# A change to a kernel

A Trainium2 kernel in Tile for eight cores. Each change is traced through the code before it is run; then its result is given, and at the end why.

## The inputs

From the reference program:

~~~python
kernel_name = 'mk_prb_d1_jaxref_r4_178fbd'
_drawn_inputs = setup_float32
def setup_float32(seed: int=0):
    np.random.seed(seed)
    _w = jnp.asarray
    def _L0_attn_setup():
        import jax, jax.numpy as jnp
        import numpy as np
        B, T, DM = (4, 512, 256)
        H, DK, DV = (16, 64, 64)
        key = jax.random.key(0)
        ks = jax.random.split(key, 6)
        s = 0.02
        x = jax.random.normal(ks[0], (B, T, DM), dtype=jnp.float32)
        Wq = jax.random.normal(ks[1], (H, DM, DK), dtype=jnp.float32) * s
        Wk = jax.random.normal(ks[2], (H, DM, DK), dtype=jnp.float32) * s
        Wv = jax.random.normal(ks[3], (H, DM, DV), dtype=jnp.float32) * s
        Wo = jax.random.normal(ks[4], (H * DV, DM), dtype=jnp.float32) * s
        bo = jnp.zeros((DM,), dtype=jnp.float32)
        return {'x': x, 'Wq': Wq, 'Wk': Wk, 'Wv': Wv, 'Wo': Wo, 'bo': bo}
    _L0_attn_in = _L0_attn_setup()
    def _L0_ffn_setup():
        import jax, jax.numpy as jnp
        import numpy as np
        B, S, D = (2, 512, 256)
        I = 128
        E = 16
        TOP_K = 2
        def _mlp(x, wg, wu, wd):
            return jnp.einsum('bsi,id->bsd', jax.nn.silu(x @ wg) * (x @ wu), wd)
        key = jax.random.key(0)
        ks = jax.random.split(key, 10)
        sc_d = 1.0 / np.sqrt(D)
        sc_i = 1.0 / np.sqrt(I)
        return {'x': jax.random.normal(ks[0], (B, S, D), dtype=jnp.float32), 'gate_w': jax.random.normal(ks[1], (D, E), dtype=jnp.float32) * sc_d, 'gate_b': jnp.zeros((E,), dtype=jnp.float32), 'shared_wg': jax.random.normal(ks[2], (D, I), dtype=jnp.float32) * sc_d, 'shared_wu': jax.random.normal(ks[3], (D, I), dtype=jnp.float32) * sc_d, 'shared_wd': jax.random.normal(ks[4], (I, D), dtype=jnp.float32) * sc_i, 'experts_wg': jax.random.normal(ks[5], (E, D, I), dtype=jnp.float32) * sc_d, 'experts_wu': jax.random.normal(ks[6], (E, D, I), dtype=jnp.float32) * sc_d, 'experts_wd': jax.random.normal(ks[7], (E, I, D), dtype=jnp.float32) * sc_i}
    _L0_ffn_in = _L0_ffn_setup()
    _d = {'L0_attn_x': _L0_attn_in['x'], 'L0_attn_Wq': _L0_attn_in['Wq'], 'L0_attn_Wk': _L0_attn_in['Wk'], 'L0_attn_Wv': _L0_attn_in['Wv'], 'L0_attn_Wo': _L0_attn_in['Wo'], 'L0_attn_bo': _L0_attn_in['bo'], 'L0_ffn_gate_w': _L0_ffn_in['gate_w'], 'L0_ffn_gate_b': _L0_ffn_in['gate_b'], 'L0_ffn_shared_wg': _L0_ffn_in['shared_wg'], 'L0_ffn_shared_wu': _L0_ffn_in['shared_wu'], 'L0_ffn_shared_wd': _L0_ffn_in['shared_wd'], 'L0_ffn_experts_wg': _L0_ffn_in['experts_wg'], 'L0_ffn_experts_wu': _L0_ffn_in['experts_wu'], 'L0_ffn_experts_wd': _L0_ffn_in['experts_wd']}
    _x0 = _d['L0_attn_x']
    _d['L0_attn_x'] = jax.random.normal(jax.random.fold_in(jax.random.key(0), 1), (16, 512, 256), dtype=_x0.dtype)
    del _x0
    return _d
def setup_float32(seed=0):
    import zlib
    import numpy as np
    out = dict(_drawn_inputs(seed))
    spreads = {'L0_attn_bo': (0.0, 0.379), 'L0_ffn_gate_b': (0.0, 0.1)}
    factors = {'L0_attn_Wq': 8.0, 'L0_attn_Wk': 8.0, 'L0_attn_Wv': 5.061, 'L0_attn_Wo': 5.084}
    for name, (base, spread) in spreads.items():
        noise = np.random.default_rng([zlib.crc32(name.encode()), seed]).standard_normal(out[name].shape)
        drawn = base * np.exp(spread * noise) if base else spread * noise
        out[name] = jnp.asarray(drawn.astype(out[name].dtype))
    for name, factor in factors.items():
        out[name] = (out[name] * factor).astype(out[name].dtype)
    return out
def setup_inputs():
    return {k: jnp.asarray(v).astype(jnp.bfloat16) for k, v in setup_float32(0).items()}
~~~

## The kernel

This version passes the check below.

~~~python
import contextlib
from concourse import bass, mybir
from concourse.libnrt import (
    PhysicalAddress,
    get_dma_mask_from_physical,
    logical_to_physical_core_id,
)
BF = mybir.dt.bfloat16
F32 = mybir.dt.float32
U32 = mybir.dt.uint32
I32 = mybir.dt.int32
ACTF = mybir.ActivationFunctionType
ALU = mybir.AluOpType
AX = mybir.AxisListType
ET = mybir.EngineType
_SH = ("core_a", "core_b", "hbm")
def input_shard_spec():
    return {"L0_attn_x": (_SH, None, None)}
def _mask_from(src_logical, dst_logical, node):
    s = logical_to_physical_core_id(src_logical, node, trn_type="TRN2")
    d = logical_to_physical_core_id(dst_logical, node, trn_type="TRN2")
    return get_dma_mask_from_physical(s, d), d
def kernel(tc, ins, outs):
    nc = tc.nc
    x_d = ins["L0_attn_x"]
    out_d = outs[0]
    pid = nc.sync.partition_id()
    NT = 8
    D = 256
    H = 16
    DK = 64
    E = 16
    I = 128
    NM = 32
    NP = 4
    with contextlib.ExitStack() as ctx:
        ent = ctx.enter_context
        const = ent(tc.sbuf_pool(name="const", bufs=1))
        big = ent(tc.sbuf_pool(name="big", bufs=1))
        wk = ent(tc.sbuf_pool(name="wk", bufs=2))
        ptp = ent(tc.sbuf_pool(name="ptp", bufs=4))
        ps_s = ent(tc.psum_pool(name="ps_s", bufs=2))
        ps_g = ent(tc.psum_pool(name="ps_g", bufs=2))
        ps_c = ent(tc.psum_pool(name="ps_c", bufs=2))
        scr_x = tc.dram_tile([NM * 128, D], BF, name="scr_x")
        scr_y = tc.dram_tile([NM * 128, D], BF, name="scr_y")
        x_sb = big.tile([128, NT, D], BF, name="x_sb")
        for b in range(2):
            nc.sync.dma_start(
                out=x_sb[:, 4 * b : 4 * b + 4, :],
                in_=x_d[b, :, :].rearrange("(j p) d -> p j d", p=128),
            )
        wq = big.tile([128, 2, H, DK], BF, name="wq")
        wkk = big.tile([128, 2, H, DK], BF, name="wkk")
        wv = big.tile([128, H, 2, DK], BF, name="wv")
        def wload(wt, nm, h0, h1):
            src = ins["L0_attn_" + nm][h0:h1, :, :].rearrange("h (p c) k -> p h c k", p=128)
            if nm == "Wv":
                nc.sync.dma_start(out=wt[:, h0:h1], in_=src)
            else:
                for c in range(2):
                    nc.sync.dma_start(out=wt[:, c, h0:h1], in_=src[:, :, c])
        wload(wkk, "Wk", 0, 8)
        wload(wq, "Wq", 0, 8)
        gw = const.tile([128, 2, E], BF, name="gw")
        nc.sync.dma_start(out=gw[:], in_=ins["L0_ffn_gate_w"][:, :].rearrange("(p c) e -> p c e", p=128))
        gb = const.tile([128, E], BF, name="gb")
        nc.sync.dma_start(out=gb[:], in_=ins["L0_ffn_gate_b"][None, :].to_broadcast([128, E]))
        wload(wv, "Wv", 0, 8)
        wload(wv, "Wv", 8, 16)
        wload(wkk, "Wk", 8, 16)
        wload(wq, "Wq", 8, 16)
        bo = const.tile([128, D], BF, name="bo")
        nc.sync.dma_start(out=bo[:], in_=ins["L0_attn_bo"][None, :].to_broadcast([128, D]))
        zt = const.tile([128, 2048], BF, name="zt")
        nc.gpsimd.memset(zt[:], 0.0)
        for g in range(4):
            nc.sync.dma_start(out=scr_x[g * 1024 : (g + 1) * 1024, :].rearrange("(p j) d -> p (j d)", p=128), in_=zt[:])
        wg = big.tile([128, E + 1, 2, I], BF, name="wg")
        wu = big.tile([128, E + 1, 2, I], BF, name="wu")
        wd = big.tile([128, E + 1, D], BF, name="wd")
        for h in range(2):
            es = slice(8 * h, 8 * h + 8)
            nc.sync.dma_start(out=wg[:, es], in_=ins["L0_ffn_experts_wg"][es, :, :].rearrange("e (p c) i -> p e c i", p=128))
            nc.sync.dma_start(out=wu[:, es], in_=ins["L0_ffn_experts_wu"][es, :, :].rearrange("e (p c) i -> p e c i", p=128))
        nc.sync.dma_start(out=wg[:, E], in_=ins["L0_ffn_shared_wg"][:, :].rearrange("(p c) i -> p c i", p=128))
        nc.sync.dma_start(out=wu[:, E], in_=ins["L0_ffn_shared_wu"][:, :].rearrange("(p c) i -> p c i", p=128))
        nc.sync.dma_start(out=wd[:, E], in_=ins["L0_ffn_shared_wd"][:, :])
        nc.sync.dma_start(out=wd[:, 0:E], in_=ins["L0_ffn_experts_wd"][:, :, :].rearrange("e i d -> i e d"))
        wo = big.tile([128, 8, D], BF, name="wo")
        nc.sync.dma_start(out=wo[:], in_=ins["L0_attn_Wo"][:, :].rearrange("(c p) d -> p c d", p=128))
        warm = const.tile([128, 1], F32, name="warm")
        nc.vector.memset(warm[:], 1.0)
        epst = const.tile([128, 1], F32, name="epst")
        nc.vector.memset(epst[:], 1e-5)
        nc.scalar.activation(warm[:], warm[:], ACTF.Sqrt)
        ident = const.tile([128, 128], BF, name="ident")
        nc.gpsimd.memset(ident[:], 0.0)
        nc.gpsimd.affine_select(out=ident[:], in_=ident[:], compare_op=ALU.not_equal, fill=1.0, base=0, pattern=[[-1, 128]], channel_multiplier=1)
        iota16 = const.tile([128, E], F32, name="iota16")
        nc.gpsimd.iota(iota16[:], pattern=[[1, E]], base=0, channel_multiplier=0, allow_small_or_imprecise_dtypes=True)
        kthr = const.tile([128, 8], F32, name="kthr")
        nc.gpsimd.iota(kthr[:], pattern=[[128, 8]], base=0, channel_multiplier=0, allow_small_or_imprecise_dtypes=True)
        iotam = const.tile([1, NM], F32, name="iotam")
        nc.gpsimd.iota(iotam[:], pattern=[[1, NM]], base=0, channel_multiplier=0, allow_small_or_imprecise_dtypes=True)
        ones = const.tile([128, 128], BF, name="ones")
        nc.gpsimd.memset(ones[:], 1.0)
        onef = const.tile([128, E], F32, name="onef")
        nc.gpsimd.memset(onef[:], 1.0)
        ltri = const.tile([128, 128], BF, name="ltri")
        nc.gpsimd.affine_select(out=ltri[:], in_=ones[:], compare_op=ALU.is_gt, fill=0.0, base=0, pattern=[[1, 128]], channel_multiplier=-1)
        vx = big.tile([128, NT, H, DK + 1], BF, name="vx")
        nc.gpsimd.memset(vx[:, :, :, DK : DK + 1], 1.0)
        st = const.tile([128, NT, 6], F32, name="st")
        mv = const.tile([128, NT, 2], F32, name="mv")
        rstd = const.tile([128, NT], F32, name="rstd")
        xn = big.tile([128, NT, D], BF, name="xn")
        xnT = big.tile([128, 2, NT * 128], BF, name="xnT")
        for b in range(2):
            for t in range(4 * b, 4 * b + 4):
                nc.vector.bn_stats(st[:, t, :], x_sb[:, t, :])
                nc.vector.bn_aggr(mv[:, t, :], st[:, t, :])
            sl = slice(4 * b, 4 * b + 4)
            nc.scalar.activation(rstd[:, sl], mv[:, sl, 1], ACTF.Sqrt, bias=epst[:])
            nc.vector.reciprocal(rstd[:, sl], rstd[:, sl])
            for t in range(4 * b, 4 * b + 4):
                nc.vector.tensor_scalar(xn[:, t, :], x_sb[:, t, :], mv[:, t, 0:1], rstd[:, t : t + 1], ALU.subtract, ALU.mult)
            for c in range(2):
                tp = ps_g.tile([128, 512], BF, name="tp", tag="g")
                for j in range(4):
                    nc.tensor.transpose(tp[:, j * 128 : (j + 1) * 128], xn[:, 4 * b + j, c::2], ident[:])
                nc.vector.tensor_copy(xnT[:, c, b * 512 : (b + 1) * 512], tp[:])
        nc.scalar.activation(warm[:], rstd[:, 4:5], ACTF.Exp)
        lg = ps_g.tile([128, NT, E], F32, name="lg", tag="g")
        for t in range(NT):
            for c in range(2):
                nc.tensor.matmul(lg[:, t, :], xnT[:, c, t * 128 : (t + 1) * 128], gw[:, c, :], start=(c == 0), stop=(c == 1))
        sg = const.tile([128, NT, E], F32, name="sg")
        nc.vector.tensor_tensor(sg[:], lg[:], gb[:].unsqueeze(1).to_broadcast([128, NT, E]), ALU.add)
        nc.scalar.activation(sg[:], sg[:], ACTF.Exp, scale=-1.0)
        nc.vector.tensor_scalar(sg[:], sg[:], 1.0, None, ALU.add)
        nc.vector.reciprocal(sg[:], sg[:])
        mx = const.tile([128, NT, 8], F32, name="mx")
        ix = const.tile([128, NT, 8], U32, name="ix")
        for t in range(NT):
            nc.vector.max(mx[:, t, :], sg[:, t, :])
            nc.vector.max_index(ix[:, t, :], mx[:, t, :], sg[:, t, :])
        ixf = const.tile([128, 2, NT], F32, name="ixf")
        nc.vector.tensor_copy(ixf[:].rearrange("p k t -> p t k"), ix[:, :, 0:2])
        sm = const.tile([128, NT], F32, name="sm")
        nc.vector.tensor_tensor(sm[:], mx[:, :, 0], mx[:, :, 1], ALU.add)
        nc.vector.reciprocal(sm[:], sm[:])
        wtop = const.tile([128, NT, 2], F32, name="wtop")
        nc.vector.tensor_tensor(wtop[:], mx[:, :, 0:2], sm[:].unsqueeze(2).to_broadcast([128, NT, 2]), ALU.mult)
        oh = const.tile([128, 2, NT, E], F32, name="oh")
        nc.vector.tensor_tensor(
            oh[:].rearrange("p k t e -> p (k t) e"),
            iota16[:].unsqueeze(1).to_broadcast([128, 2 * NT, E]),
            ixf[:].rearrange("p k t -> p (k t)").unsqueeze(2).to_broadcast([128, 2 * NT, E]),
            ALU.is_equal,
        )
        mm = const.tile([128, NT, E], BF, name="mm")
        nc.vector.tensor_tensor(mm[:], oh[:, 0], oh[:, 1], ALU.add)
        rk = ps_c.tile([128, NT + 1, E], F32, name="rk", tag="c")
        for t in range(NT):
            for u in range(t):
                nc.tensor.matmul(rk[:, t, :], ones[:], mm[:, u, :], start=(u == 0), stop=False)
            nc.tensor.matmul(rk[:, t, :], ltri[:], mm[:, t, :], start=(t == 0), stop=True)
        for u in range(NT):
            nc.tensor.matmul(rk[:, NT, :], ones[:], mm[:, u, :], start=(u == 0), stop=(u == NT - 1))
        ce = const.tile([128, E, 8], F32, name="ce")
        nc.vector.tensor_tensor(ce[:], rk[:, NT, :].unsqueeze(2).to_broadcast([128, E, 8]), kthr[:].unsqueeze(1).to_broadcast([128, E, 8]), ALU.is_gt)
        cnt = const.tile([128, E], F32, name="cnt")
        nc.vector.tensor_reduce(cnt[:], ce[:], axis=AX.X, op=ALU.add)
        endc = const.tile([128, E], F32, name="endc")
        nc.vector.tensor_tensor_scan(endc[:], onef[:], cnt[:], 0.0, ALU.mult, ALU.add)
        nc.vector.tensor_tensor(cnt[:], endc[:], cnt[:], ALU.subtract)
        posb = const.tile([128, NT, E], F32, name="posb")
        nc.vector.scalar_tensor_tensor(posb[:], cnt[:].unsqueeze(1).to_broadcast([128, NT, E]), 128.0, rk[:, 0:NT, :], ALU.mult, ALU.add)
        nc.vector.tensor_tensor(oh[:], oh[:], posb[:].unsqueeze(1).to_broadcast([128, 2, NT, E]), ALU.mult)
        slf = const.tile([128, 2, NT], F32, name="slf")
        nc.vector.tensor_reduce(slf[:], oh[:], axis=AX.X, op=ALU.add)
        slot = const.tile([128, 2, NT], U32, name="slot")
        nc.vector.tensor_copy(slot[:], slf[:])
        te = const.tile([1, NM, E], F32, name="te")
        nc.vector.tensor_tensor(te[:], endc[0:1, :].unsqueeze(1).to_broadcast([1, NM, E]), iotam[:].unsqueeze(2).to_broadcast([1, NM, E]), ALU.is_le)
        tef = const.tile([1, NM], F32, name="tef")
        nc.vector.tensor_reduce(tef[:], te[:], axis=AX.X, op=ALU.add)
        tei = const.tile([1, NM], I32, name="tei")
        nc.vector.tensor_scalar(tei[:], tef[:], float(E - 1), None, ALU.min)
        prev = []
        for t in range(NT):
            for k in range(2):
                i = nc.gpsimd.indirect_dma_start(
                    out=scr_x[:, :],
                    out_offset=bass.IndirectOffsetOnAxis(ap=slot[:, k, t : t + 1], axis=0),
                    in_=xn[:, t, :],
                    in_offset=None,
                )
                for q in prev:
                    tc.declare_no_dep(i.ins, q.ins, reason="rows of two scatters are distinct slots")
                prev.append(i)
        res = big.tile([128, NT, D], F32, name="res")
        for t in range(NT):
            nc.gpsimd.tensor_tensor(res[:, t, :], x_sb[:, t, :], xn[:, t, :], ALU.add)
            nc.gpsimd.tensor_tensor(res[:, t, :], res[:, t, :], bo[:], ALU.add)
        ctxT = big.tile([128, 8, NT * 128], BF, name="ctxT")
        osb = big.tile([128, NT, D], BF, name="osb")
        gath = big.tile([128, 8, NT, D], BF, name="gath")
        def vproj(b):
            for j in range(4):
                t = 4 * b + j
                for hf in range(2):
                    vp = ps_g.tile([128, 512], F32, name="vp", tag="g")
                    for c in range(2):
                        nc.tensor.matmul(vp[:], xnT[:, c, t * 128 : (t + 1) * 128], wv[:, hf * 8 : hf * 8 + 8, c, :], start=(c == 0), stop=(c == 1))
                    nc.scalar.copy(vx[:, t, hf * 8 : hf * 8 + 8, 0:DK], vp[:].rearrange("p (h k) -> p h k", k=DK))
        def qkproj(b, qd):
            bs = slice(b * 512, (b + 1) * 512)
            kT = wk.tile([128, 2, 512], BF, name="kT")
            qT = wk.tile([128, 2, 512], BF, name="qT")
            for k in range(2):
                p = 2 * qd + k
                for dst, w in ((kT, wkk), (qT, wq)):
                    pp = ps_g.tile([128, 512], F32, name="pp", tag="g")
                    for c in range(2):
                        nc.tensor.matmul(pp[:], w[:, c, 2 * p : 2 * p + 2, :], xnT[:, c, bs], start=(c == 0), stop=(c == 1))
                    if dst is kT:
                        nc.scalar.copy(dst[:, k, :], pp[:])
                    else:
                        nc.vector.tensor_copy(dst[:, k, :], pp[:])
            return kT, qT
        def scores(kT, qT, k, i, out_ap_of, q0):
            for hh in range(2):
                pr = slice(64 * hh, 64 * hh + 64)
                nc.tensor.matmul(out_ap_of(hh), kT[pr, k, i * 128 : (i + 1) * 128], qT[pr, k, q0:512])
        def mask(pt, o):
            nc.gpsimd.affine_select(out=pt[:, :, o : o + 128], in_=pt[:, :, o : o + 128], compare_op=ALU.is_ge, fill=0.0, base=0, pattern=[[0, 2], [1, 128]], channel_multiplier=-1)
        def sc_exp(kT, qT):
            pts = {}
            for k in range(2):
                sA = ps_s.tile([128, 2, 512], F32, name="sA", tag="s")
                scores(kT, qT, k, 0, lambda hh: sA[:, hh, :], 0)
                pA = ptp.tile([128, 2, 512], BF, name="pA")
                nc.scalar.activation(pA[:], sA[:], ACTF.Exp, scale=0.125)
                mask(pA, 0)
                sB = ps_s.tile([128, 2, 512], F32, name="sB", tag="s")
                scores(kT, qT, k, 1, lambda hh: sB[:, hh, 0:384], 128)
                scores(kT, qT, k, 3, lambda hh: sB[:, hh, 384:512], 384)
                pB = ptp.tile([128, 2, 512], BF, name="pB")
                nc.scalar.activation(pB[:], sB[:], ACTF.Exp, scale=0.125)
                for o in (0, 384):
                    mask(pB, o)
                pts[k, 0] = (pA, 0)
                pts[k, 1] = (pB, -128)
                pts[k, 3] = (pB, 0)
            sC = ps_s.tile([128, 2, 512], F32, name="sC", tag="s")
            for k in range(2):
                scores(kT, qT, k, 2, lambda hh: sC[:, hh, k * 256 : k * 256 + 256], 256)
            pC = ptp.tile([128, 2, 512], BF, name="pC")
            nc.scalar.activation(pC[:], sC[:], ACTF.Exp, scale=0.125)
            for o in (0, 256):
                mask(pC, o)
            pts[0, 2] = (pC, -256)
            pts[1, 2] = (pC, 0)
            return pts
        def pv(b, qd, pts):
            p0 = 2 * qd
            cs = wk.tile([128, 4, 4, DK], BF, name="cs")
            rc = wk.tile([128, 4, 4], F32, name="rc")
            for j in range(4):
                cp = ps_c.tile([128, 4, DK + 1], F32, name="cp", tag="c")
                for k in range(2):
                    for hh in range(2):
                        for i in range(j + 1):
                            pt, off = pts[k, i]
                            nc.tensor.matmul(
                                cp[:, 2 * k + hh, :],
                                pt[:, hh, off + j * 128 : off + (j + 1) * 128],
                                vx[:, 4 * b + i, 2 * (p0 + k) + hh, :],
                                start=(i == 0),
                                stop=(i == j),
                            )
                nc.vector.reciprocal(rc[:, j, :], cp[:, :, DK])
                nc.vector.tensor_tensor(cs[:, j], cp[:, :, 0:DK], rc[:, j, :].unsqueeze(2).to_broadcast([128, 4, DK]), ALU.mult)
            ct = ps_c.tile([128, 2, 4, 128], BF, name="ct", tag="c")
            for k in range(2):
                for j in range(4):
                    nc.tensor.transpose(ct[:, k, j, :], cs[:, j, 2 * k : 2 * k + 2, :], ident[:])
            nc.vector.tensor_copy(ctxT[:, p0 : p0 + 2, b * 512 : (b + 1) * 512], ct[:].rearrange("p k j q -> p k (j q)"))
        hTs = big.tile([128, NT * 128], BF, name="hTs")
        def glu(gp, up, dst):
            th = wk.tile([128, 512], F32, name="th")
            nc.scalar.activation(th[:], gp[:], ACTF.Tanh, scale=0.5)
            hg = wk.tile([128, 512], F32, name="hg")
            nc.vector.scalar_tensor_tensor(hg[:], th[:], 1.0, gp[:], ALU.add, ALU.mult)
            nc.vector.scalar_tensor_tensor(dst, hg[:], 0.5, up[:], ALU.mult, ALU.mult)
        def shared(b):
            bs = slice(b * 512, (b + 1) * 512)
            gp = ps_g.tile([128, 512], F32, name="gp", tag="g")
            for c in range(2):
                nc.tensor.matmul(gp[:], wg[:, E, c, :], xnT[:, c, bs], start=(c == 0), stop=(c == 1))
            up = ps_g.tile([128, 512], F32, name="up", tag="g")
            for c in range(2):
                nc.tensor.matmul(up[:], wu[:, E, c, :], xnT[:, c, bs], start=(c == 0), stop=(c == 1))
            glu(gp, up, hTs[:, bs])
        def moe_group(g):
            xe = wk.tile([128, 4, D], BF, name="xe", bufs=3)
            nc.sync.dma_start(out=xe[:], in_=scr_x[g * 512 : (g + 1) * 512, :].rearrange("(j p) d -> p j d", p=128))
            tp = ps_c.tile([128, 2, 512], BF, name="xt", tag="c")
            for c in range(2):
                for j in range(4):
                    nc.tensor.transpose(tp[:, c, j * 128 : (j + 1) * 128], xe[:, j, c::2], ident[:])
            xeT = wk.tile([128, 2, 512], BF, name="xeT")
            nc.vector.tensor_copy(xeT[:], tp[:])
            _, ev = nc.values_load_multi_w_load_instructions(
                tei[0:1, 4 * g : 4 * g + 4], engines=[ET.PE], min_val=0, max_val=E - 1,
                skip_runtime_bounds_check_because="a count of at most 16 clamped to 15 when written",
            )
            gp = ps_g.tile([128, 512], F32, name="gp", tag="g")
            up = ps_g.tile([128, 512], F32, name="up", tag="g")
            for w, ps in ((wg, gp), (wu, up)):
                for j in range(4):
                    js = slice(j * 128, (j + 1) * 128)
                    for c in range(2):
                        nc.tensor.matmul(ps[:, js], w[:, bass.ds(ev[j], 1), c, :], xeT[:, c, js], start=(c == 0), stop=(c == 1))
            hT = wk.tile([128, 512], BF, name="hT")
            glu(gp, up, hT[:])
            ysb = wk.tile([128, 4, D], BF, name="ysb")
            for m in range(2):
                yp = ps_c.tile([128, 2, D], F32, name="yp", tag="c")
                for u in range(2):
                    j = 2 * m + u
                    nc.tensor.matmul(yp[:, u, :], hT[:, j * 128 : (j + 1) * 128], wd[:, bass.ds(ev[j], 1), :])
                if m:
                    nc.vector.tensor_copy(ysb[:, 2 * m : 2 * m + 2, :], yp[:])
                else:
                    nc.scalar.copy(ysb[:, 2 * m : 2 * m + 2, :], yp[:])
            nc.sync.dma_start(out=scr_y[g * 512 : (g + 1) * 512, :].rearrange("(j p) d -> p j d", p=128), in_=ysb[:])
        def combine(b):
            for t in range(4 * b, 4 * b + 4):
                for k in range(2):
                    yg = wk.tile([128, D], BF, name="yg", bufs=8)
                    nc.gpsimd.indirect_dma_start(
                        out=yg[:],
                        out_offset=None,
                        in_=scr_y[:, :],
                        in_offset=bass.IndirectOffsetOnAxis(ap=slot[:, k, t : t + 1], axis=0),
                    )
                    nc.vector.scalar_tensor_tensor(res[:, t, :], yg[:], wtop[:, t, k : k + 1], res[:, t, :], ALU.mult, ALU.add)
        def outp(b):
            for j in range(4):
                t = 4 * b + j
                ts = slice(t * 128, (t + 1) * 128)
                op = ps_c.tile([128, D], F32, name="op", tag="c")
                nc.tensor.matmul(op[:], hTs[:, ts], wd[:, E, :], start=True, stop=False)
                for p in range(8):
                    nc.tensor.matmul(op[:], ctxT[:, p, ts], wo[:, p, :], start=False, stop=(p == 7))
                nc.vector.tensor_tensor(osb[:, t, :], op[:], res[:, t, :], ALU.add)
        def own_store(t0, n):
            b = t0 // 4
            j0 = t0 % 4
            dst = out_d[b, j0 * 128 : (j0 + n) * 128, :].rearrange("(j p) d -> p j d", p=128)
            nc.sync.dma_start(out=dst, in_=osb[:, t0 : t0 + n, :], cond=pid == 0, cond_hint=False)
        def send(cc, k):
            n = NT // NP
            sl = slice(k * n, (k + 1) * n)
            for arm in tc.SwitchCoreId([ET.Pool], n=256):
                rank = arm.logical % 8
                base = arm.logical - rank
                if rank:
                    mask, dphys = _mask_from(arm.logical, base, arm.node_id_4)
                    pa = PhysicalAddress.from_phys(dphys, node_id=arm.node_id_4)
                    cc.remote_dma(
                        gath[:, rank, sl, :],
                        osb[:, sl, :],
                        remote_sem=cc.sems[k],
                        pid=pa.pnc,
                        routing_id=pa.rid,
                        dma_engine_mask=mask,
                    )
                else:
                    if k == 0:
                        cc.wait_entry_barrier(synchronizes=[gath[:]])
                    tot = 0
                    for r in range(1, 8):
                        tot += bin(_mask_from(base + r, base, arm.node_id_4)[0]).count("1")
                    cc.wait_inc(cc.sems[k], tot, acquire=[gath[:, :, sl, :]])
        def gstore(k):
            n = NT // NP
            t0 = k * n
            b = t0 // 4
            j0 = t0 % 4
            for r in range(1, 8):
                dst = out_d[2 * r + b, j0 * 128 : (j0 + n) * 128, :].rearrange("(j p) d -> p j d", p=128)
                nc.sync.dma_start(out=dst, in_=gath[:, r, t0 : t0 + n, :], cond=pid == 0, cond_hint=False)
        with tc.collective(replica_groups=[list(range(8))], shared_outs=[gath[:]], sems=NP) as cc:
            units = [(b, qd) for b in range(2) for qd in range(4)]
            live = {}
            def front(n):
                b, qd = units[n]
                kT, qT = qkproj(b, qd)
                live[n] = sc_exp(kT, qT)
            def finish(b):
                outp(b)
                for k in (2 * b, 2 * b + 1):
                    own_store(2 * k, 2)
                    send(cc, k)
                    gstore(k)
            front(0)
            vproj(0)
            gi = 0
            for n in range(8):
                if n + 1 < 8:
                    front(n + 1)
                    if n + 1 == 4:
                        vproj(1)
                pv(units[n][0], units[n][1], live.pop(n))
                if n == 2:
                    shared(0)
                    shared(1)
                if n >= 3 and gi < 8:
                    for _ in range(3):
                        if gi < 8:
                            moe_group(gi)
                            gi += 1
                if n == 5:
                    combine(0)
                    combine(1)
                    finish(0)
            finish(1)
~~~

## The check

Each version is built for the chip and then run in the instruction-level simulator with its race detector on. The run must end, and the outputs must be finite and agree with the reference within bounds. A version can fail by a data race, a semaphore race, a deadlock, NaN or inf, wrong values, a read of memory that it has not written, or a refusal by the build. The simulator fills memory that was never written with NaN and refuses most reads of bytes that still belong to an earlier tile. Tile gives a tile its slot at its first write; tiles of one tag take their slots in the order in which the code first writes them, while other ready work may be reordered; a deadlock over slots is found when the kernel is built. The race detector takes semaphore waits and drains, with what follows from them, as order. Queue order serves between TensorE's matmuls and transposes, except in the row-tile case below; on another engine it does not order a compute instruction's write after an earlier compute instruction's read, whatever the distance. It also counts as data races, when nothing orders them, two engines on one PSUM bank and 32-partition quadrant, reads included; two matmuls from different row tiles of one tiling mode into one bank and quadrant; and two Pool instructions in which different Q7 cores both read or both write the same 16 partitions, the cores being counted from each operand's start partition. A wait on an engine's compute instruction covers its earlier compute instructions. Most reads of SBUF or PSUM bytes last written under another tensor's name are refused, padding included.

## Change 1, to the kernel above

~~~diff
--- before.py
+++ after.py
@@ -40,15 +40,14 @@
         wk = ent(tc.sbuf_pool(name="wk", bufs=2))
         ptp = ent(tc.sbuf_pool(name="ptp", bufs=4))
         ps_s = ent(tc.psum_pool(name="ps_s", bufs=2))
-        ps_g = ent(tc.psum_pool(name="ps_g", bufs=2))
-        ps_c = ent(tc.psum_pool(name="ps_c", bufs=2))
+        ps_g = ent(tc.psum_pool(name="ps_g", bufs=4))
         scr_x = tc.dram_tile([NM * 128, D], BF, name="scr_x")
         scr_y = tc.dram_tile([NM * 128, D], BF, name="scr_y")
         x_sb = big.tile([128, NT, D], BF, name="x_sb")
-        for b in range(2):
+        for b, j0, n in ((0, 0, 2), (0, 2, 2), (1, 0, 4)):
             nc.sync.dma_start(
-                out=x_sb[:, 4 * b : 4 * b + 4, :],
-                in_=x_d[b, :, :].rearrange("(j p) d -> p j d", p=128),
+                out=x_sb[:, 4 * b + j0 : 4 * b + j0 + n, :],
+                in_=x_d[b, j0 * 128 : (j0 + n) * 128, :].rearrange("(j p) d -> p j d", p=128),
             )
         wq = big.tile([128, 2, H, DK], BF, name="wq")
         wkk = big.tile([128, 2, H, DK], BF, name="wkk")
@@ -73,7 +72,6 @@
         bo = const.tile([128, D], BF, name="bo")
         nc.sync.dma_start(out=bo[:], in_=ins["L0_attn_bo"][None, :].to_broadcast([128, D]))
         zt = const.tile([128, 2048], BF, name="zt")
-        nc.gpsimd.memset(zt[:], 0.0)
         for g in range(4):
             nc.sync.dma_start(out=scr_x[g * 1024 : (g + 1) * 1024, :].rearrange("(p j) d -> p (j d)", p=128), in_=zt[:])
         wg = big.tile([128, E + 1, 2, I], BF, name="wg")
@@ -109,8 +107,12 @@
         nc.gpsimd.memset(onef[:], 1.0)
         ltri = const.tile([128, 128], BF, name="ltri")
         nc.gpsimd.affine_select(out=ltri[:], in_=ones[:], compare_op=ALU.is_gt, fill=0.0, base=0, pattern=[[1, 128]], channel_multiplier=-1)
+        nc.gpsimd.memset(zt[:], 0.0)
         vx = big.tile([128, NT, H, DK + 1], BF, name="vx")
         nc.gpsimd.memset(vx[:, :, :, DK : DK + 1], 1.0)
+        for _ in range(40):
+            wp = ps_g.tile([128, 128], F32, name="wp", tag="g")
+            nc.tensor.matmul(wp[:], ident[:], ident[:])
         st = const.tile([128, NT, 6], F32, name="st")
         mv = const.tile([128, NT, 2], F32, name="mv")
         rstd = const.tile([128, NT], F32, name="rstd")
@@ -161,7 +163,7 @@
         )
         mm = const.tile([128, NT, E], BF, name="mm")
         nc.vector.tensor_tensor(mm[:], oh[:, 0], oh[:, 1], ALU.add)
-        rk = ps_c.tile([128, NT + 1, E], F32, name="rk", tag="c")
+        rk = ps_g.tile([128, NT + 1, E], F32, name="rk", tag="g")
         for t in range(NT):
             for u in range(t):
                 nc.tensor.matmul(rk[:, t, :], ones[:], mm[:, u, :], start=(u == 0), stop=False)
@@ -189,7 +191,7 @@
         tei = const.tile([1, NM], I32, name="tei")
         nc.vector.tensor_scalar(tei[:], tef[:], float(E - 1), None, ALU.min)
         prev = []
-        for t in range(NT):
+        def scatter(t):
             for k in range(2):
                 i = nc.gpsimd.indirect_dma_start(
                     out=scr_x[:, :],
@@ -200,10 +202,6 @@
                 for q in prev:
                     tc.declare_no_dep(i.ins, q.ins, reason="rows of two scatters are distinct slots")
                 prev.append(i)
-        res = big.tile([128, NT, D], F32, name="res")
-        for t in range(NT):
-            nc.gpsimd.tensor_tensor(res[:, t, :], x_sb[:, t, :], xn[:, t, :], ALU.add)
-            nc.gpsimd.tensor_tensor(res[:, t, :], res[:, t, :], bo[:], ALU.add)
         ctxT = big.tile([128, 8, NT * 128], BF, name="ctxT")
         osb = big.tile([128, NT, D], BF, name="osb")
         gath = big.tile([128, 8, NT, D], BF, name="gath")
@@ -225,7 +223,7 @@
                     pp = ps_g.tile([128, 512], F32, name="pp", tag="g")
                     for c in range(2):
                         nc.tensor.matmul(pp[:], w[:, c, 2 * p : 2 * p + 2, :], xnT[:, c, bs], start=(c == 0), stop=(c == 1))
-                    if dst is kT:
+                    if dst is kT and (b or qd == 0):
                         nc.scalar.copy(dst[:, k, :], pp[:])
                     else:
                         nc.vector.tensor_copy(dst[:, k, :], pp[:])
@@ -269,7 +267,7 @@
             cs = wk.tile([128, 4, 4, DK], BF, name="cs")
             rc = wk.tile([128, 4, 4], F32, name="rc")
             for j in range(4):
-                cp = ps_c.tile([128, 4, DK + 1], F32, name="cp", tag="c")
+                cp = ps_g.tile([128, 4, DK + 1], F32, name="cp", tag="g")
                 for k in range(2):
                     for hh in range(2):
                         for i in range(j + 1):
@@ -283,7 +281,7 @@
                             )
                 nc.vector.reciprocal(rc[:, j, :], cp[:, :, DK])
                 nc.vector.tensor_tensor(cs[:, j], cp[:, :, 0:DK], rc[:, j, :].unsqueeze(2).to_broadcast([128, 4, DK]), ALU.mult)
-            ct = ps_c.tile([128, 2, 4, 128], BF, name="ct", tag="c")
+            ct = ps_g.tile([128, 2, 4, 128], BF, name="ct", tag="g")
             for k in range(2):
                 for j in range(4):
                     nc.tensor.transpose(ct[:, k, j, :], cs[:, j, 2 * k : 2 * k + 2, :], ident[:])
@@ -307,7 +305,7 @@
         def moe_group(g):
             xe = wk.tile([128, 4, D], BF, name="xe", bufs=3)
             nc.sync.dma_start(out=xe[:], in_=scr_x[g * 512 : (g + 1) * 512, :].rearrange("(j p) d -> p j d", p=128))
-            tp = ps_c.tile([128, 2, 512], BF, name="xt", tag="c")
+            tp = ps_g.tile([128, 2, 512], BF, name="xt", tag="g")
             for c in range(2):
                 for j in range(4):
                     nc.tensor.transpose(tp[:, c, j * 128 : (j + 1) * 128], xe[:, j, c::2], ident[:])
@@ -328,35 +326,36 @@
             glu(gp, up, hT[:])
             ysb = wk.tile([128, 4, D], BF, name="ysb")
             for m in range(2):
-                yp = ps_c.tile([128, 2, D], F32, name="yp", tag="c")
+                yp = ps_g.tile([128, 2, D], F32, name="yp", tag="g")
                 for u in range(2):
                     j = 2 * m + u
                     nc.tensor.matmul(yp[:, u, :], hT[:, j * 128 : (j + 1) * 128], wd[:, bass.ds(ev[j], 1), :])
-                if m:
-                    nc.vector.tensor_copy(ysb[:, 2 * m : 2 * m + 2, :], yp[:])
-                else:
-                    nc.scalar.copy(ysb[:, 2 * m : 2 * m + 2, :], yp[:])
+                nc.scalar.copy(ysb[:, 2 * m : 2 * m + 2, :], yp[:])
             nc.sync.dma_start(out=scr_y[g * 512 : (g + 1) * 512, :].rearrange("(j p) d -> p j d", p=128), in_=ysb[:])
-        def combine(b):
-            for t in range(4 * b, 4 * b + 4):
-                for k in range(2):
-                    yg = wk.tile([128, D], BF, name="yg", bufs=8)
-                    nc.gpsimd.indirect_dma_start(
-                        out=yg[:],
-                        out_offset=None,
-                        in_=scr_y[:, :],
-                        in_offset=bass.IndirectOffsetOnAxis(ap=slot[:, k, t : t + 1], axis=0),
-                    )
-                    nc.vector.scalar_tensor_tensor(res[:, t, :], yg[:], wtop[:, t, k : k + 1], res[:, t, :], ALU.mult, ALU.add)
+        acc = big.tile([128, NT, D], F32, name="acc")
+        def combine(t):
+            yg = wk.tile([128, 2, D], BF, name="yg", bufs=4)
+            for k in range(2):
+                nc.gpsimd.indirect_dma_start(
+                    out=yg[:, k, :],
+                    out_offset=None,
+                    in_=scr_y[:, :],
+                    in_offset=bass.IndirectOffsetOnAxis(ap=slot[:, k, t : t + 1], axis=0),
+                )
+            nc.vector.tensor_scalar(acc[:, t, :], yg[:, 0, :], wtop[:, t, 0:1], None, ALU.mult)
+            nc.vector.scalar_tensor_tensor(acc[:, t, :], yg[:, 1, :], wtop[:, t, 1:2], acc[:, t, :], ALU.mult, ALU.add)
         def outp(b):
             for j in range(4):
                 t = 4 * b + j
                 ts = slice(t * 128, (t + 1) * 128)
-                op = ps_c.tile([128, D], F32, name="op", tag="c")
-                nc.tensor.matmul(op[:], hTs[:, ts], wd[:, E, :], start=True, stop=False)
+                op = ps_g.tile([128, D], F32, name="op", tag="g")
+                nc.tensor.matmul(op[:], ident[:], x_sb[:, t, :], start=True, stop=False)
+                nc.tensor.matmul(op[:], ident[:], xn[:, t, :], start=False, stop=False)
+                nc.tensor.matmul(op[:], ones[0:1, :], bo[0:1, :], start=False, stop=False)
+                nc.tensor.matmul(op[:], hTs[:, ts], wd[:, E, :], start=False, stop=False)
                 for p in range(8):
                     nc.tensor.matmul(op[:], ctxT[:, p, ts], wo[:, p, :], start=False, stop=(p == 7))
-                nc.vector.tensor_tensor(osb[:, t, :], op[:], res[:, t, :], ALU.add)
+                nc.vector.tensor_tensor(osb[:, t, :], op[:], acc[:, t, :], ALU.add)
         def own_store(t0, n):
             b = t0 // 4
             j0 = t0 % 4
@@ -409,8 +408,11 @@
                     gstore(k)
             front(0)
             vproj(0)
-            gi = 0
+            plan = {3: (0, 1, 2), 4: (3, 4, 5), 5: (6, 7)}
             for n in range(8):
+                if n < 4:
+                    scatter(2 * n)
+                    scatter(2 * n + 1)
                 if n + 1 < 8:
                     front(n + 1)
                     if n + 1 == 4:
@@ -419,13 +421,13 @@
                 if n == 2:
                     shared(0)
                     shared(1)
-                if n >= 3 and gi < 8:
-                    for _ in range(3):
-                        if gi < 8:
-                            moe_group(gi)
-                            gi += 1
+                for g in plan.get(n, ()):
+                    moe_group(g)
                 if n == 5:
-                    combine(0)
-                    combine(1)
+                    for t in range(4):
+                        combine(t)
                     finish(0)
+                if n == 6:
+                    for t in range(4, 8):
+                        combine(t)
             finish(1)
~~~

### Trace

1. Hunks in diff order.
 - Pools: `ps_c` goes and `ps_g` gets `bufs=4`. The `x_sb` load is split into three DMAs.
 - `nc.gpsimd.memset(zt[:], 0.0)` leaves its place between the `zt` tile call and the `for g in range(4)` DMAs, and comes back after `ltri`.
 - Forty `wp` matmuls on `ident` are added in tag `g`.
 - `rk`, `cp`, `ct`, `xt`, `yp` and `op` move to tag `g`.
 - The scatters become `scatter(t)`, called two tiles at a time for n = 0..3. `res` goes.
 - The `kT` copy picks its engine by `b` and `qd`. Both `ysb` copies go to ScalarE.
 - `combine` works per tile into the new `acc`, with `yg` as [128, 2, D] in 4 buffers.
 - `op` takes in `x_sb`, `xn` and `bo` by matmul. `osb` adds `acc`.
 - `plan` replaces `gi`.

2. PSUM space. `sA`, `sB` and `sC` hold 2*512*4 = 4096 bytes, two banks each. With `bufs=2`, `ps_s` takes 4 banks. The largest `g` tiles are 2048 bytes: `pp` 512*4, `ct` 2*4*128*2, `xt` 2*512*2, `yp` 2*256*4. Tag `g` takes 4 banks, for a total of 8 out of 8. The Trainium skill's PSUM page gives 8 banks of 2 KiB, so it fits. `rk` is 9*16*4 = 576 bytes and `cp` is 4*65*4 = 1040 bytes, each inside one bank.

3. SBUF. `acc` is 8*256*4 = 8 KiB, the size of `res`. `yg` was 8*512 bytes and is now 4*1024 bytes, equal. There is no growth.

4. The `x_sb` split. (0,0,2) fills slots 0:2 from rows 0:256 of batch 0, (0,2,2) fills slots 2:4 from rows 256:512, and (1,0,4) fills slots 4:8 from rows 0:512 of batch 1. All eight slots are covered, in the old layout. `bn_stats` reads them afterwards in code order.

5. The move of the `zt` memset. After the change the code order is:
 `zt = const.tile([128, 2048], BF, name="zt")`
 `nc.sync.dma_start(out=scr_x[g * 1024 : ...], in_=zt[:])` for g = 0, 1, 2, 3
 then the weight loads, `warm`, `epst`, `ident`, the iotas, `ones`, `onef` and `ltri`, and only then
 `nc.gpsimd.memset(zt[:], 0.0)`.
 Question: does anything write `zt` before the first DMA reads it? The tile call writes nothing. Between the call and the DMAs there is no other line. `zt` appears nowhere else in the kernel.

6. Could scheduling place the memset first all the same? Dependencies are recorded from accesses in the order the code issues them. For g = 0 the DMA reads `zt` with no earlier writer, so there is no read-after-write edge. The memset comes later and overlaps the reads, so the recorded relation is write-after-read: the memset must wait for the four DMAs. Reordering of ready work cannot lift it above them. The DMAs therefore read 4096 bytes on each of 128 partitions that no instruction has written under the name `zt`.

7. What follows from that read? `zt` gets its slot at its first write, which is now the memset, behind the reads. The DMAs read a tile without written contents, and the check refuses a read of memory that was never written. Were the read let through, the bytes would be NaN, and `scr_x` would hold NaN in every padding slot. `moe_group` transposes whole blocks of `scr_x` through matmul against `ident`, where, if a transpose multiplies as an ordinary matmul does, a NaN row spreads over its block. NaN would come later than the read itself, however.

8. Warm matmuls. `ident` is written by the memset and `affine_select` above, so the operands exist. Each `wp` is written once with the default start and never read. Forty tiles over four slots need only release after their own write. All are TensorE full-array writes, and queue order serves there. This closes.

9. Scatters. Trips: n=0 calls `scatter(0)` and `scatter(1)`; n=1 calls 2 and 3; n=2 calls 4 and 5; n=3 calls 6 and 7. `plan` starts at n=3 with group 0, after `scatter(7)` in that trip. The 16 scatters all precede the first `xe` load in code order, and `slot` and `xn` are complete. The exempted pairs are scatters only, so the zero DMAs and the `xe` loads keep their edges to `scr_x`.

10. `plan` covers 0,1,2 / 3,4,5 / 6,7: eight groups, all written to `scr_y` by the end of the plan at n=5. `combine(0..3)` follows in the same trip, and `combine(4..7)` at n=6. `finish(0)` reads `acc` tiles 0..3, `finish(1)` reads 4..7, each written earlier. `shared` fills `hTs` at n=2.

11. Tag `g` waits. In `moe_group`, `xt` is evacuated to `xeT`, then `gp` and `up` live together until `glu`, then `yp` for m=0 and m=1. At most two tiles are needed together by one consumer, against four slots. `pv` needs one `cp` at a time and then `ct`. No cycle over slots appears.

12. `outp`. The first matmul has `start=True` with `ident` and `x_sb[:, t, :]`, giving x. Next come `xn`, then `ones[0:1, :]` with `bo[0:1, :]`, a K=1 product that adds the bias to all 128 output rows, then `hTs` and eight `ctxT` terms, the last with `stop`. This equals the old `res` start plus the old sum, apart from rounding. Could the K=1 matmul collide as a different row tile? It starts at partition 0, as the full matmuls do; the array mode differs, and the check names row tiles of one tiling mode. It closes. All operands are bf16 and in SBUF.

13. `combine`. `tensor_scalar` reads `yg[:, 0, :]`, and the following op reads `yg[:, 1, :]` and `acc`; both halves are gathered first. `osb` adds `op` in PSUM and `acc` in SBUF, one PSUM input. The ScalarE copies of `yp` read PSUM and write SBUF, which ScalarE may do.

14. Weighing. One fault stands, and it holds on every schedule: the four zero-fill DMAs read `zt` before its only write. It is met near the start, before any value could spread. The likeliest report is a read of unwritten memory; a complaint by the build about an unplaced tile, or NaN later on, are less likely forms of the same fault. The forecast is a failure by reading memory never written.

Verdict before the run: it reads memory that it has not written, or goes out of bounds (chance of passing: 3 in 100).

### Result

The version read memory that it had not written, or went out of bounds.

~~~text
concourse.bass_interp.WorkerFailure: Worker process crashed during simulation: 1 (exit code 1), 2 (exit code 1), 3 (exit code 1), 4 (exit code 1), 5 (exit code 1), 6 (exit code 1), 7 (exit code 1), 8 (exit code 1)
Worker 1 raised RuntimeError: Attempt to read data for sbuf tensor zt_141 (id: 13) accessed memory that's uninitialized
(The other workers' errors are in this exception's `raised`, and on stderr.)
~~~

## Trying a fix

Steps 5 to 7 found this fault. The message's `zt_141` is the tile `zt`, read by the four `scr_x` DMAs before its only memset. A repair must issue those reads after the memset. Moving the loop, not the memset back, keeps the constants first on the Pool engine.

~~~diff
--- before.py
+++ after.py
@@ -73,6 +73,4 @@
         nc.sync.dma_start(out=bo[:], in_=ins["L0_attn_bo"][None, :].to_broadcast([128, D]))
         zt = const.tile([128, 2048], BF, name="zt")
-        for g in range(4):
-            nc.sync.dma_start(out=scr_x[g * 1024 : (g + 1) * 1024, :].rearrange("(p j) d -> p (j d)", p=128), in_=zt[:])
         wg = big.tile([128, E + 1, 2, I], BF, name="wg")
         wu = big.tile([128, E + 1, 2, I], BF, name="wu")
@@ -109,4 +107,6 @@
         nc.gpsimd.affine_select(out=ltri[:], in_=ones[:], compare_op=ALU.is_gt, fill=0.0, base=0, pattern=[[1, 128]], channel_multiplier=-1)
         nc.gpsimd.memset(zt[:], 0.0)
+        for g in range(4):
+            nc.sync.dma_start(out=scr_x[g * 1024 : (g + 1) * 1024, :].rearrange("(p j) d -> p (j d)", p=128), in_=zt[:])
         vx = big.tile([128, NT, H, DK + 1], BF, name="vx")
         nc.gpsimd.memset(vx[:, :, :, DK : DK + 1], 1.0)
~~~

Each of the four DMAs now has the memset as its earlier writer and waits for it. The loop still precedes every `scatter` call, so all 4096 rows are zeroed before the slots are filled. No tile or byte is added, and PSUM stays at 8 banks. What remains is a fault that the early stop hid, perhaps in the shared tag `g`, the unread `wp` tiles or the one-row bias matmul. Chance of passing: 83 in 100.

The patched version passed the check.

The run confirms that the four reads of `zt` needed the memset ahead of them; the patched version was not run on a chip. The patch cures the fault. It gives up the early place of the zero-fill DMAs, now written behind the weight loads, but keeps the late memset. Returning the memset to its old place would also mend it. The change's other hunks were not tested alone.

## Why change 1 failed

The rule comes from the check: most reads of memory never written are refused, these DMAs' reads of `zt` among them. Tile records dependencies in code order; in the original kernel the memset stood before the loop, and the read-after-write edge protected the reads.

On a chip, stale SBUF bytes would go to `scr_x` in place of zeros. The scatters overwrite the used slots, and `combine` gathers only those.

The trace in hindsight. Steps 5 and 6 decided it, and both hold.

Step 7's "a NaN row spreads over its block" is a guess: no run shows how `nc.tensor.transpose` treats NaN, and padding rows are never gathered. The patched version fills `zt` before the reads, so it does not test that guess. Step 8's "default start" and step 12's "the array mode differs" also rest on unprinted behaviour. The patched version keeps the forty `wp` matmuls, the K=1 bias product, the four `g` slots and the per-tile scatters and combines, so the doubts of steps 8 and 12 close in the simulator; the chip is not settled by it.

To carry over. When a change moves a fill such as a memset later in Tile code, check that it still precedes, in code order, every read that relies on it, since Tile turns a late fill into a write that waits for the reads.
